# A change to a kernel

A Trainium2 kernel in Tile for eight cores. Each change is traced through the code before it is run; then its result is given, and at the end why.

## The inputs

From the reference program:

~~~python
kernel_name = 'mk_xattn_ffn_d1_seqx_r4_24dd10'
~~~

The reference program's inputs, by name, type and shape, before any split over the cores:

~~~text
x: bfloat16 [4, 512, 512]
ctx_512: bfloat16 [4, 512, 128]
L0_ffn_gate_w: bfloat16 [8, 512]
L0_ffn_w1: bfloat16 [8, 512, 352]
L0_ffn_w2: bfloat16 [8, 352, 512]
L0_ffn_w3: bfloat16 [8, 512, 352]
L0_ffn_sw1: bfloat16 [512, 352]
L0_ffn_sw2: bfloat16 [352, 512]
L0_ffn_sw3: bfloat16 [512, 352]
~~~

## The kernel

This version passes the check below.

~~~python
import concourse.bass as bass
import concourse.tile as tile
from concourse import mybir
from concourse.libnrt import PhysicalAddress, get_dma_mask_from_physical, logical_to_physical_core_id
BF = mybir.dt.bfloat16
F32 = mybir.dt.float32
I32 = mybir.dt.int32
U32 = mybir.dt.uint32
ACT = mybir.ActivationFunctionType
OP = mybir.AluOpType
PE, ACTE, DVE, POOL, SP = (mybir.EngineType.PE, mybir.EngineType.Activation, mybir.EngineType.DVE,
                           mybir.EngineType.Pool, mybir.EngineType.SP)
NB = 2
NG = 8
D = 16
E = 512
T = 512
H = 352
HP = 384
NE = 8
CAP = 64
NOV = 3
def input_shard_spec():
    return {
        "x": (("core_a", "core_b"), "hbm", None),
        "ctx_512": (("core_a", "core_b"), None, None),
    }
def kernel(tc: tile.TileContext, ins: dict, outs: list) -> None:
    nc = tc.nc
    x, ctx = ins["x"], ins["ctx_512"]
    gate_w = ins["L0_ffn_gate_w"]
    w1, w3, w2 = ins["L0_ffn_w1"], ins["L0_ffn_w3"], ins["L0_ffn_w2"]
    sw1, sw3, sw2 = ins["L0_ffn_sw1"], ins["L0_ffn_sw3"], ins["L0_ffn_sw2"]
    out = outs[0]
    with (
        tc.sbuf_pool(name="const", bufs=1) as cp,
        tc.sbuf_pool(name="work", bufs=2) as wp,
        tc.sbuf_pool(name="pexp", bufs=3) as pp,
        tc.psum_pool(name="ps_s", bufs=2) as ps_s,
        tc.psum_pool(name="ps_m", bufs=1) as ps_m,
        tc.psum_pool(name="ps_h", bufs=2) as ps_h,
    ):
        x_sb = cp.tile([128, NB, E], BF, name="x_sb")
        c_sb = cp.tile([128, 4, 128], BF, name="c_sb")
        g_sb = cp.tile([8, E], BF, name="g_sb")
        xr = x[0].rearrange("(b p) e -> b p e", p=128)
        nc.sync.dma_start(out=x_sb[:, 0, :], in_=xr[0])
        nc.scalar.dma_start(out=c_sb[:], in_=ctx[0].rearrange("(c p) e -> p c e", p=128))
        nc.sync.dma_start(out=x_sb[:, 1, :], in_=xr[1])
        nc.sync.dma_start(out=g_sb[:], in_=gate_w[:, :])
        w1s = cp.tile([128, 4, (NE + 1) * HP], BF, name="w1s")
        w3s = cp.tile([128, 4, (NE + 1) * HP], BF, name="w3s")
        w2s = cp.tile([128, NE + 1, 3, E], BF, name="w2s")
        for e in (NE, *range(NE)):
            a1, a3, a2 = (sw1, sw3, sw2) if e == NE else (w1[e], w3[e], w2[e])
            nc.sync.dma_start(out=w1s[:, :, e * HP:e * HP + H], in_=a1.rearrange("(p c) h -> p c h", c=4))
            nc.sync.dma_start(out=w3s[:, :, e * HP:e * HP + H], in_=a3.rearrange("(p c) h -> p c h", c=4))
            nc.sync.dma_start(out=w2s[:, e, 0:2, :], in_=a2[0:256].rearrange("(c p) d -> p c d", p=128))
            nc.sync.dma_start(out=w2s[0:96, e, 2, :], in_=a2[256:352])
        ones = cp.tile([128, 128], BF, name="ones")
        nc.gpsimd.memset(ones[:], 1.0)
        ident = cp.tile([128, 128], BF, name="ident")
        nc.gpsimd.affine_select(out=ident[:], in_=ones[:], compare_op=OP.is_equal, fill=0.0,
                                base=0, pattern=[[-1, 128]], channel_multiplier=1)
        kx = cp.tile([128, 4, NG, 32], BF, name="kx")
        nc.gpsimd.memset(kx[:, :, :, 16:32], 0.0)
        nc.gpsimd.memset(kx[:, :, :, 16:17], 1.0)
        nc.vector.tensor_copy(kx[:, :, :, 0:16], c_sb[:].rearrange("p c (g d) -> p c g d", d=16))
        xq = cp.tile([128, NB, 2, 4, 4, 32], BF, name="xq")
        for G in range(2):
            nc.gpsimd.memset(xq[:, 0, G, :, :, 16:32], 0.0)
        def late_constants():
            for G in range(2):
                nc.gpsimd.memset(xq[:, 1, G, :, :, 16:32], 0.0)
            nc.gpsimd.iota(iota8[:], pattern=[[1, 8]], base=0, channel_multiplier=0,
                           allow_small_or_imprecise_dtypes=True)
            nc.gpsimd.iota(slots[:], pattern=[[1, CAP]], base=1, channel_multiplier=0,
                           allow_small_or_imprecise_dtypes=True)
            nc.gpsimd.affine_select(out=tri[:], in_=ones[:], compare_op=OP.is_ge, fill=0.0,
                                    base=0, pattern=[[1, 128]], channel_multiplier=-1)
            nc.gpsimd.memset(ovp[:], 0.0)
            for w in (w1s, w3s):
                nc.gpsimd.memset(w[:].rearrange("p c (e h) -> p c e h", h=HP)[:, :, :, H:HP], 0.0)
        iota8 = cp.tile([128, 8], F32, name="iota8")
        slots = cp.tile([128, CAP], BF, name="slots")
        tri = cp.tile([128, 128], BF, name="tri")
        ovp = cp.tile([128, NB, 4, 16], F32, name="ovp")
        def rstd_of(var, tag):
            v = wp.tile([128, 1], F32, tag=tag + "v")
            vh = wp.tile([128, 1], F32, tag=tag + "vh")
            yi = wp.tile([128, 1], I32, tag=tag + "yi")
            a = wp.tile([128, 1], F32, tag=tag + "a")
            ys = [wp.tile([128, 1], F32, tag=tag + f"y{i}", name=f"{tag}y{i}") for i in range(3)]
            nc.vector.tensor_scalar(v[:], var, 1e-5, None, OP.add)
            nc.vector.tensor_scalar(yi[:], v[:].bitcast(I32), 1, None, OP.arith_shift_right)
            nc.vector.tensor_scalar(vh[:], v[:], 0.5, None, OP.mult)
            nc.vector.tensor_scalar(ys[0][:].bitcast(I32), yi[:], -1.0, float(0x5F3759DF), OP.mult, OP.add)
            y = ys[0]
            for i in (1, 2):
                nc.vector.tensor_scalar(a[:], y[:], y[:], vh[:], OP.mult, OP.mult)
                nc.vector.tensor_scalar(ys[i][:], a[:], 1.5, y[:], OP.subtract, OP.mult)
                y = ys[i]
            return y
        def layernorm(src, dsts, tag):
            st = wp.tile([128, 6], F32, tag=tag + "st")
            mv = wp.tile([128, 2], F32, tag=tag + "mv")
            nc.vector.bn_stats(st[:], src)
            nc.vector.bn_aggr(mv[:], st[:])
            r = rstd_of(mv[:, 1:2], tag)
            for dst, part in dsts:
                nc.vector.tensor_scalar(dst, part, mv[:, 0:1], r[:], OP.subtract, OP.mult)
        kT = cp.tile([128, 2, T], BF, name="kT")
        qT = cp.tile([128, NB, 2, 4, 128], BF, name="qT")
        def k_transposes():
            for G in range(2):
                tp = ps_h.tile([128, T], BF, tag="h", name="tpk")
                for c in range(4):
                    nc.tensor.transpose(tp[:, c * 128:(c + 1) * 128], kx[:, c, G * 4:G * 4 + 4, :], ident[:])
                nc.scalar.copy(kT[:, G], tp[:])
        def q_norm(b):
            xv = x_sb[:, b, :].rearrange("p (G r i d) -> p G i r d", G=2, r=4, i=4)
            layernorm(x_sb[:, b, :], [(xq[:, b, G, :, :, 0:16], xv[:, G]) for G in range(2)], "n")
        def q_transposes(b, split):
            for G in range(2):
                tp = ps_h.tile([128, 4, 128], BF, tag="h", name="tpq")
                for i in range(4):
                    nc.tensor.transpose(tp[:, i, :], xq[:, b, G, i].rearrange("p r d -> p (r d)"), ident[:])
                (nc.scalar.copy if split and G else nc.vector.tensor_copy)(qT[:, b, G], tp[:])
        K2_LIMIT = 182.0
        ALL_SAFE = 0x45800000
        flag = cp.tile([1, 1], F32, name="flag")
        safe = []
        def guard_flag():
            sq = wp.tile([128, 32, 16], F32, tag="sq", bufs=1)
            mt = wp.tile([128, 32], F32, tag="mt", bufs=1)
            fl = wp.tile([128, 32], BF, tag="fl", bufs=1)
            cv = c_sb[:].rearrange("p c (g d) -> p (c g) d", d=16)
            nc.gpsimd.tensor_tensor(sq[:], cv, cv, OP.mult)
            w = 8
            while w > 1:
                nc.gpsimd.tensor_tensor(sq[:, :, 0:w], sq[:, :, 0:w], sq[:, :, w:2 * w], OP.add)
                w //= 2
            nc.gpsimd.tensor_tensor(mt[:], sq[:, :, 0], sq[:, :, 1], OP.add)
            nc.gpsimd.tensor_scalar(fl[:], mt[:], K2_LIMIT, None, OP.is_le)
            yield
            fp = ps_h.tile([1, 32], F32, tag="h", name="fp")
            nc.tensor.matmul(fp[:], lhsT=ones[:, 0:1], rhs=fl[:], start=True, stop=True)
            nc.vector.tensor_reduce(flag[:], fp[:], axis=mybir.AxisListType.X, op=OP.add)
            safe.append(nc.values_load(flag[0:1, 0:1].bitcast(I32), engines=[PE, DVE], min_val=0, max_val=ALL_SAFE,
                                       skip_runtime_bounds_check_because="it counts among 128 * 32"))
        def guard(b):
            with tc.If(safe[0] < ALL_SAFE):
                mx = wp.tile([128, 2, 4, 4], F32, tag="mx", bufs=1)
                for half in range(2):
                    for i in range(4):
                        for p in range(2):
                            s_ps = ps_s.tile([128, 2, T], F32, tag="s", name="g_ps")
                            for rr in range(2):
                                r0 = 32 * (2 * p + rr)
                                nc.tensor.matmul(s_ps[:, rr, :], lhsT=qT[r0:r0 + 32, b, half, i, :],
                                                 rhs=kT[r0:r0 + 32, half, :], start=True, stop=True)
                            nc.vector.tensor_reduce(mx[:, half, i, 2 * p:2 * p + 2], s_ps[:],
                                                    axis=mybir.AxisListType.X, op=OP.max)
                nc.vector.tensor_scalar(xq[:, b, :, :, :, 16], mx[:], -1.0, None, OP.mult)
                q_transposes(b, False)
        y1 = cp.tile([128, NB, E], F32, name="y1")
        tiles = [(b, half, i, p) for b in range(NB) for half in range(2) for i in range(4) for p in range(2)]
        s_of, p_of, o_of = {}, {}, {}
        def qk(j):
            b, half, i, p = tiles[j]
            s_of[j] = s_ps = ps_s.tile([128, 2, 4, 128], F32, tag="s", name="s_ps")
            for c in range(4):
                for rr in range(2):
                    r0 = 32 * (2 * p + rr)
                    nc.tensor.matmul(s_ps[:, rr, c, :],
                                     lhsT=kT[r0:r0 + 32, half, c * 128:(c + 1) * 128],
                                     rhs=qT[r0:r0 + 32, b, half, i, :],
                                     start=True, stop=True)
        def expo(j):
            p_of[j] = pe = pp.tile([128, 2, 4, 128], BF, tag="p", name="pe")
            nc.scalar.activation(pe[:], s_of.pop(j)[:], ACT.Exp, scale=0.25)
        def pv(j):
            b, half, i, p = tiles[j]
            if (i, p) == (0, 0):
                o_of[0] = ps_m.tile([128, 512], F32, tag="o", name="o_ps")
            o_ps, pe = o_of[0][:, 0:272].rearrange("p (h d) -> p h d", d=17), p_of.pop(j)
            for rr in range(2):
                for c in range(4):
                    nc.tensor.matmul(o_ps[:, (2 * p + rr) * 4 + i, :], lhsT=pe[:, rr, c, :],
                                     rhs=kx[:, c, half * 4 + 2 * p + rr, 0:17], start=(c == 0), stop=(c == 3))
            if (i, p) == (3, 1):
                r = wp.tile([128, 16], F32, tag="r")
                at = wp.tile([128, 16, D], F32, tag="at")
                nc.vector.reciprocal(r[:], o_ps[:, :, 16])
                nc.vector.tensor_tensor(at[:], o_ps[:, :, 0:16], r[:].unsqueeze(2).to_broadcast([128, 16, D]), OP.mult)
                sl = slice(half * 256, half * 256 + 256)
                nc.vector.tensor_tensor(y1[:, b, sl], at[:].rearrange("p h d -> p (h d)"), x_sb[:, b, sl], OP.add)
        gT = cp.tile([128, 4, 8], BF, name="gT")
        def gate_setup():
            tp = ps_h.tile([128, 4, 8], BF, tag="h", name="tpg")
            gr = g_sb[:].rearrange("e (p c) -> e c p", c=4)
            for c in range(4):
                nc.tensor.transpose(tp[:, c, :], gr[:, c, :], ident[0:8, 0:8])
            nc.vector.tensor_copy(gT[:], tp[:])
        ob = cp.tile([128, NB, E], BF, name="ob")
        def block(b):
            n_alloc = [0, 0]
            def bank(shape, dt, name):
                n_alloc[0] += 1
                if b and n_alloc[0] % 2:
                    big = ps_s.tile([128, 2, 4, 128], F32, tag="s", name=name)
                    flat = big[:, 0].rearrange("p c q -> p (c q)")
                    if dt == BF:
                        flat = flat.bitcast(BF)
                else:
                    flat = ps_h.tile([128, 512 if dt == F32 else 1024], dt, tag="h", name=name)[:]
                n = 1
                for s in shape:
                    n *= s
                flat = flat[:, 0:n]
                if len(shape) == 2:
                    return flat.rearrange("p (a b) -> p a b", b=shape[1])
                if len(shape) == 3:
                    return flat.rearrange("p (a b c) -> p a b c", b=shape[1], c=shape[2])
                return flat
            def ybank(name):
                n_alloc[1] += 1
                return ps_m.tile([128, E], F32, tag="o" if b and n_alloc[1] % 2 else "y", name=name)
            evac = nc.scalar.copy if b else nc.vector.tensor_copy
            xn2 = wp.tile([128, E], BF, tag="xn2")
            layernorm(y1[:, b, :], [(xn2[:], y1[:, b, :])], "m")
            xs2 = xn2[:].rearrange("p (d c) -> p c d", c=4)
            yield
            yield
            yield
            x2T = wp.tile([128, 4, 128], BF, tag="x2T")
            tp = bank([4, 128], BF, "tpx")
            for c in range(4):
                nc.tensor.transpose(tp[:, c, :], xs2[:, c, :], ident[:])
            evac(x2T[:], tp)
            yield
            lg = bank([8], F32, "lg")
            for c in range(4):
                nc.tensor.matmul(lg, lhsT=x2T[:, c, :], rhs=gT[:, c, :], start=(c == 0), stop=(c == 3))
            th = wp.tile([128, 8], F32, tag="th")
            s = wp.tile([128, 8], F32, tag="sg")
            m8 = wp.tile([128, 8], F32, tag="m8")
            i8 = wp.tile([128, 8], U32, tag="i8")
            idf = wp.tile([128, 2], F32, tag="idf")
            den = wp.tile([128, 1], F32, tag="den")
            rc = wp.tile([128, 1], F32, tag="rc")
            wk = wp.tile([128, 2], F32, tag="wk")
            e2 = wp.tile([128, 8], F32, tag="e2")
            em = wp.tile([128, 8], BF, tag="em")
            c1 = wp.tile([128, 8], F32, tag="c1")
            cw = wp.tile([128, 8], F32, tag="cw")
            nc.scalar.activation(th[:], lg, ACT.Tanh, scale=0.5)
            nc.vector.tensor_scalar(s[:], th[:], 0.5, 0.5, OP.mult, OP.add)
            nc.vector.max(m8[:], s[:])
            nc.vector.max_index(i8[:], m8[:], s[:])
            nc.vector.tensor_copy(idf[:], i8[:, 0:2])
            nc.vector.tensor_scalar(e2[:], iota8[:], idf[:, 1:2], None, OP.is_equal)
            nc.vector.scalar_tensor_tensor(em[:], iota8[:], idf[:, 0:1], e2[:], OP.is_equal, OP.add)
            nc.vector.tensor_scalar(den[:], m8[:, 0:1], m8[:, 1:2], 1e-20, OP.add, OP.add)
            nc.vector.reciprocal(rc[:], den[:])
            nc.vector.tensor_scalar(wk[:], m8[:, 0:2], rc[:], 1.25, OP.mult, OP.mult)
            nc.vector.tensor_scalar(c1[:], e2[:], wk[:, 1:2], None, OP.mult)
            nc.vector.tensor_scalar(cw[:], iota8[:], idf[:, 0:1], wk[:, 0:1], OP.is_equal, OP.mult)
            nc.gpsimd.tensor_tensor(cw[:], cw[:], c1[:], OP.add)
            hps = {}
            def up(key, w, rhs, e, chunks=range(3)):
                hp = bank([2, len(chunks), w], F32, "hp")
                for i, ws in enumerate((w1s, w3s)):
                    for k, hc in enumerate(chunks):
                        for c in range(4):
                            col = bass.ds(e * HP + hc * 128, 128) if not isinstance(e, int) else \
                                slice(e * HP + hc * 128, e * HP + hc * 128 + 128)
                            nc.tensor.matmul(hp[:, i, k, :], lhsT=ws[:, c, col], rhs=rhs(c),
                                             start=(c == 0), stop=(c == 3))
                hps[key] = hp
            def act(key):
                hp = hps.pop(key)
                n, w = hp.shape[2], hp.shape[3]
                t = wp.tile([128, 3, CAP], F32, tag="t", bufs=3, name="t")
                m1 = wp.tile([128, 3, CAP], F32, tag="m1", bufs=3, name="m1")
                a = wp.tile([128, 3, CAP], BF, tag="a", bufs=6, name="a")
                t, m1, a = [v[:].rearrange("p k w -> p (k w)")[:, 0:n * w].rearrange("p (k w) -> p k w", w=w)
                            for v in (t, m1, a)]
                nc.scalar.activation(t, hp[:, 0], ACT.Tanh, scale=0.5)
                nc.vector.scalar_tensor_tensor(m1, t, 1.0, hp[:, 0], OP.add, OP.mult)
                nc.vector.tensor_tensor(a, m1, hp[:, 1], OP.mult)
                return a
            sh = []
            up("s0", 128, lambda c: x2T[:, c, :], NE, [0])
            yield
            sh.append(act("s0"))
            up("s1", 128, lambda c: x2T[:, c, :], NE, [1])
            yield
            pc = bank([2, 8], F32, "pc")
            nc.tensor.matmul(pc[:, 0, :], lhsT=tri[:], rhs=em[:], start=True, stop=True)
            nc.tensor.matmul(pc[:, 1, :], lhsT=ones[:], rhs=em[:], start=True, stop=True)
            q1 = wp.tile([128, 8], BF, tag="q1")
            cnt = wp.tile([128, 8], F32, tag="cnt")
            P = wp.tile([128, NE, CAP], BF, tag="P")
            Pw = wp.tile([128, NE, CAP], BF, tag="Pw")
            nc.vector.tensor_tensor(q1[:], pc[:, 0, :], em[:], OP.mult)
            for hf in range(2):
                sl = slice(4 * hf, 4 * hf + 4)
                nc.vector.tensor_tensor(P[:, sl], q1[:, sl].unsqueeze(2).to_broadcast([128, 4, CAP]),
                                        slots[:].unsqueeze(1).to_broadcast([128, 4, CAP]), OP.is_equal)
            nc.vector.tensor_copy(cnt[:], pc[:, 1, :])
            nc.gpsimd.tensor_tensor(Pw[:], P[:], cw[:].unsqueeze(2).to_broadcast([128, NE, CAP]), OP.mult)
            sh.append(act("s1"))
            up("s2", 128, lambda c: x2T[:, c, :], NE, [2])
            yield
            ov = ovp[:, b]
            acc = wp.tile([128, 3 * NOV + 1, 8], F32, tag="acc")
            q2 = wp.tile([128, 8], F32, tag="q2")
            oi = wp.tile([1, 4], I32, tag="oi")
            nc.gpsimd.tensor_scalar(acc[:, 3 * NOV], cnt[:], float(CAP), None, OP.is_gt)
            nc.gpsimd.tensor_copy(ov[:, 0, 9:16], acc[:, 3 * NOV, 0:7])
            for k, d in enumerate((1, 2, 4)):
                nc.gpsimd.tensor_tensor(ov[:, k + 1, 8:16], ov[:, k, 8:16], ov[:, k, 8 - d:16 - d], OP.add)
            nc.gpsimd.tensor_scalar(q2[:], q1[:], float(CAP), None, OP.subtract)
            for k in range(NOV):
                sel = wp.tile([128, 8], F32, tag=f"sel{k}")
                nc.gpsimd.tensor_scalar(sel[:], ov[:, 3, 8:16], float(k), None, OP.is_equal)
                nc.gpsimd.tensor_tensor(sel[:], sel[:], acc[:, 3 * NOV], OP.mult)
                nc.gpsimd.tensor_tensor(acc[:, k], sel[:], q2[:], OP.mult)
                nc.gpsimd.tensor_tensor(acc[:, NOV + k], sel[:], cw[:], OP.mult)
                nc.gpsimd.tensor_tensor(acc[:, 2 * NOV + k], sel[:], iota8[:], OP.mult)
            for w in (4, 2, 1):
                nc.gpsimd.tensor_tensor(acc[:, :, 0:w], acc[:, :, 0:w], acc[:, :, w:2 * w], OP.add)
            nc.gpsimd.tensor_copy(oi[:], acc[0:1, 2 * NOV:3 * NOV + 1, 0])
            def gather(p):
                gp = bank([4, 128], F32, "gp")
                for c in range(4):
                    nc.tensor.matmul(gp[:, c, :], lhsT=xs2[:, c, :],
                                     rhs=P[:, 2 * p:2 * p + 2, :].rearrange("p e j -> p (e j)"),
                                     start=True, stop=True)
                xp = wp.tile([128, 4, 2, CAP], BF, tag="xp", bufs=3, name="xp")
                evac(xp[:].rearrange("p c e j -> p c (e j)"), gp)
                return xp
            ysh = ybank("ysh")
            def sdown(k):
                rows = 96 if k == 2 else 128
                nc.tensor.matmul(ysh[:], lhsT=sh[k][0:rows, 0, :], rhs=w2s[0:rows, NE, k, :],
                                 start=(k == 0), stop=(k == 2))
            xps = {0: gather(0)}
            sdown(0)
            sdown(1)
            yield
            sh.append(act("s2"))
            xps[1] = gather(1)
            yield
            y2 = wp.tile([128, E], F32, tag="y2")
            acts, ysb = {}, {}
            wT = wp.tile([128, 4, 128], BF, tag="wT")
            def down(p):
                ys = ybank("ys")
                for hc in range(3):
                    rows = 96 if hc == 2 else 128
                    for k in range(2):
                        nc.tensor.matmul(ys[64 * k:64 * k + 64, :], lhsT=acts[2 * p + k][0:rows, hc, :],
                                         rhs=w2s[0:rows, 2 * p + k, hc, :], start=(hc == 0), stop=(hc == 2))
                ysb[p] = o = wp.tile([128, E], BF, tag="ysb", bufs=4, name="ysb")
                evac(o[:], ys[:])
            def wtrans():
                tw = bank([4, 128], BF, "tw")
                for p in range(4):
                    nc.tensor.transpose(tw[:, p, :], Pw[:, 2 * p:2 * p + 2, :].rearrange("p e j -> p (e j)"), ident[:])
                evac(wT[:], tw)
            for p in range(4):
                up(2 * p, CAP, lambda c: xps[p][:, c, 0, :], 2 * p)
                if p == 0:
                    sdown(2)
                    nc.vector.scalar_tensor_tensor(y2[:], ysh[:], 0.5, y1[:, b, :], OP.mult, OP.add)
                yield
                acts[2 * p] = act(2 * p)
                if 1 <= p < 3:
                    xps[p + 1] = gather(p + 1)
                up(2 * p + 1, CAP, lambda c: xps[p][:, c, 1, :], 2 * p + 1)
                if p == 1:
                    wtrans()
                if p:
                    down(p - 1)
                yield
                acts[2 * p + 1] = act(2 * p + 1)
            yield
            down(3)
            vals = nc.values_load_multi_w_load_instructions(
                oi[0:1, 0:4], engines=[PE, ACTE, DVE], min_val=0, max_val=7,
                skip_runtime_bounds_check_because="sums of an expert index or of at most three ones")[1]
            yield
            for k in range(NOV):
                with tc.If(vals[3] > k):
                    sk, ck = acc[:, k, 0:1], acc[:, NOV + k, 0:1]
                    Pk = wp.tile([128, CAP], BF, tag="Pk", name="Pk")
                    Pwk = wp.tile([128, CAP], BF, tag="Pwk", name="Pwk")
                    nc.vector.tensor_scalar(Pk[:], slots[:], sk, None, OP.is_equal)
                    nc.vector.tensor_scalar(Pwk[:], slots[:], sk, ck, OP.is_equal, OP.mult)
                    gp = bank([4, CAP], F32, "gpk")
                    for c in range(4):
                        nc.tensor.matmul(gp[:, c, :], lhsT=xs2[:, c, :], rhs=Pk[:], start=True, stop=True)
                    xk = wp.tile([128, 4, CAP], BF, tag="xk", name="xk")
                    nc.vector.tensor_copy(xk[:], gp)
                    tw = bank([128], BF, "twk")
                    nc.tensor.transpose(tw[0:CAP], Pwk[:], ident[:])
                    wk_T = wp.tile([CAP, 128], BF, tag="wkT", name="wkT")
                    nc.scalar.copy(wk_T[:], tw[0:CAP])
                    up("o", CAP, lambda c: xk[:, c, :], vals[k])
                    a = act("o")
                    ys = ybank("ysk")
                    for hc in range(3):
                        rows = 96 if hc == 2 else 128
                        nc.tensor.matmul(ys[0:CAP, :], lhsT=a[0:rows, hc, :],
                                         rhs=w2s[0:rows, bass.ds(vals[k], 1), hc, :].rearrange("p o d -> p (o d)"),
                                         start=(hc == 0), stop=(hc == 2))
                    yk = wp.tile([CAP, E], BF, tag="yk", name="yk")
                    nc.scalar.copy(yk[:], ys[0:CAP, :])
                    yo = ybank("yo")
                    nc.tensor.matmul(yo[:], lhsT=wk_T[:], rhs=yk[:], start=True, stop=True)
                    nc.vector.tensor_add(y2[:], yo[:], y2[:])
            yf = ybank("yf")
            for p in range(4):
                nc.tensor.matmul(yf[:], lhsT=wT[:, p, :], rhs=ysb[p][:], start=(p == 0), stop=(p == 3))
            nc.vector.tensor_add(ob[:, b, :], yf[:], y2[:])
        every = cp.tile([128, 7, NB, E], BF, name="every")
        of = out[:, :, :].flatten_outer_dims().rearrange("(r b p) e -> b p r e", b=NB, p=128)
        def route_to_zero(arm):
            first = arm.logical - arm.logical % 8
            phys = [logical_to_physical_core_id(first + r, arm.node_id_4, trn_type="TRN2") for r in range(8)]
            return arm.logical % 8, [get_dma_mask_from_physical(p, phys[0]) for p in phys], phys[0]
        def send(cc, b):
            for arm in tc.SwitchCoreId([POOL, SP], n=512):
                rank, masks, zero = route_to_zero(arm)
                if rank:
                    pa = PhysicalAddress.from_phys(zero)
                    cc.remote_dma(every[:, rank - 1, b, :], ob[:, b, :], remote_sem=cc.sems[b],
                                  pid=pa.pnc, routing_id=pa.rid, dma_engine_mask=masks[rank])
                else:
                    nc.sync.dma_start(out=of[b, :, 0], in_=ob[:, b, :])
                    cc.wait_inc(cc.sems[b], sum(bin(m).count("1") for m in masks[1:]), acquire=[every[:, :, b, :]])
                    nc.sync.dma_start(out=of[b, :, 1:8], in_=every[:, :, b, :])
        def run(gen, n=10 ** 6):
            for _ in range(n):
                if next(gen, 0) == 0:
                    return
        with (
            tc.manual_schedule(engines={PE, ACTE, DVE}),
            tc.collective(replica_groups=[list(range(8))], shared_outs=[every[:]], sems=NB) as cc,
        ):
            warm = wp.tile([128, 1], F32, tag="warm", bufs=1)
            nc.scalar.activation(warm[:], ones[:, 0:1], ACT.Exp)
            gf = guard_flag()
            run(gf, 1)
            late_constants()
            k_transposes()
            q_norm(0)
            q_transposes(0, True)
            run(gf)
            guard(0)
            g0, g1 = block(0), block(1)
            fill = {j: (lambda: run(g0, 1)) for j in range(17, 32)}
            fill[1] = lambda: q_norm(1)
            fill[5] = lambda: q_transposes(1, False)
            fill[6] = gate_setup
            fill[10] = lambda: guard(1)
            qk(0)
            for j in range(32):
                expo(j)
                if j + 1 < 32:
                    qk(j + 1)
                if j:
                    pv(j - 1)
                if j in fill:
                    fill[j]()
            pv(31)
            for _ in range(5):
                run(g1, 1)
                run(g0, 1)
            run(g0)
            cc.wait_entry_barrier(synchronizes=[every[:]])
            send(cc, 0)
            run(g1)
            send(cc, 1)
~~~

## The check

Each version is built for the chip and then run in the instruction-level simulator with its race detector on. The run must end, and the outputs must be finite and agree with the reference within bounds. A version can fail by a data race, a semaphore race, a deadlock, NaN or inf, wrong values, a read of memory that it has not written, or a refusal by the build. The simulator fills memory that was never written with NaN and refuses most reads of bytes that still belong to an earlier tile. Tile gives a tile its slot at its first write; tiles of one tag take their slots in the order in which the code first writes them, while other ready work may be reordered; a deadlock over slots is found when the kernel is built.

## Change 1, to the kernel above

~~~diff
--- before.py
+++ after.py
@@ -20,6 +20,7 @@
 NE = 8
 CAP = 64
 NOV = 3
+BITS_OF_CAP = 0x42800000
 def input_shard_spec():
     return {
         "x": (("core_a", "core_b"), "hbm", None),
@@ -65,7 +66,6 @@
         kx = cp.tile([128, 4, NG, 32], BF, name="kx")
         nc.gpsimd.memset(kx[:, :, :, 16:32], 0.0)
         nc.gpsimd.memset(kx[:, :, :, 16:17], 1.0)
-        nc.vector.tensor_copy(kx[:, :, :, 0:16], c_sb[:].rearrange("p c (g d) -> p c g d", d=16))
         xq = cp.tile([128, NB, 2, 4, 4, 32], BF, name="xq")
         for G in range(2):
             nc.gpsimd.memset(xq[:, 0, G, :, :, 16:32], 0.0)
@@ -78,37 +78,28 @@
                            allow_small_or_imprecise_dtypes=True)
             nc.gpsimd.affine_select(out=tri[:], in_=ones[:], compare_op=OP.is_ge, fill=0.0,
                                     base=0, pattern=[[1, 128]], channel_multiplier=-1)
-            nc.gpsimd.memset(ovp[:], 0.0)
+            nc.gpsimd.iota(slots2[:], pattern=[[1, CAP]], base=CAP + 1, channel_multiplier=0,
+                           allow_small_or_imprecise_dtypes=True)
             for w in (w1s, w3s):
                 nc.gpsimd.memset(w[:].rearrange("p c (e h) -> p c e h", h=HP)[:, :, :, H:HP], 0.0)
+            for w in (*w1o, *w3o):
+                nc.gpsimd.memset(w[:, :, H:HP], 0.0)
         iota8 = cp.tile([128, 8], F32, name="iota8")
         slots = cp.tile([128, CAP], BF, name="slots")
         tri = cp.tile([128, 128], BF, name="tri")
-        ovp = cp.tile([128, NB, 4, 16], F32, name="ovp")
-        def rstd_of(var, tag):
-            v = wp.tile([128, 1], F32, tag=tag + "v")
-            vh = wp.tile([128, 1], F32, tag=tag + "vh")
-            yi = wp.tile([128, 1], I32, tag=tag + "yi")
-            a = wp.tile([128, 1], F32, tag=tag + "a")
-            ys = [wp.tile([128, 1], F32, tag=tag + f"y{i}", name=f"{tag}y{i}") for i in range(3)]
-            nc.vector.tensor_scalar(v[:], var, 1e-5, None, OP.add)
-            nc.vector.tensor_scalar(yi[:], v[:].bitcast(I32), 1, None, OP.arith_shift_right)
-            nc.vector.tensor_scalar(vh[:], v[:], 0.5, None, OP.mult)
-            nc.vector.tensor_scalar(ys[0][:].bitcast(I32), yi[:], -1.0, float(0x5F3759DF), OP.mult, OP.add)
-            y = ys[0]
-            for i in (1, 2):
-                nc.vector.tensor_scalar(a[:], y[:], y[:], vh[:], OP.mult, OP.mult)
-                nc.vector.tensor_scalar(ys[i][:], a[:], 1.5, y[:], OP.subtract, OP.mult)
-                y = ys[i]
-            return y
-        def layernorm(src, dsts, tag):
+        slots2 = cp.tile([128, CAP], BF, name="slots2")
+        w1o, w3o = [[cp.tile([128, 4, HP], BF, name=f"w{i}o{b}") for b in range(NB)] for i in (1, 3)]
+        w2o = [cp.tile([128, 3, E], BF, name=f"w2o{b}") for b in range(NB)]
+        def ln_stats(src, tag):
             st = wp.tile([128, 6], F32, tag=tag + "st")
             mv = wp.tile([128, 2], F32, tag=tag + "mv")
+            r = wp.tile([128, 1], F32, tag=tag + "r")
             nc.vector.bn_stats(st[:], src)
             nc.vector.bn_aggr(mv[:], st[:])
-            r = rstd_of(mv[:, 1:2], tag)
-            for dst, part in dsts:
-                nc.vector.tensor_scalar(dst, part, mv[:, 0:1], r[:], OP.subtract, OP.mult)
+            nc.gpsimd.tensor_scalar(r[:], mv[:, 1:2], 1e-5, -0.5, OP.add, OP.pow)
+            return mv[:, 0:1], r[:]
+        def ln_apply(stats, dst, src):
+            nc.vector.tensor_scalar(dst, src, stats[0], stats[1], OP.subtract, OP.mult)
         kT = cp.tile([128, 2, T], BF, name="kT")
         qT = cp.tile([128, NB, 2, 4, 128], BF, name="qT")
         def k_transposes():
@@ -117,9 +108,11 @@
                 for c in range(4):
                     nc.tensor.transpose(tp[:, c * 128:(c + 1) * 128], kx[:, c, G * 4:G * 4 + 4, :], ident[:])
                 nc.scalar.copy(kT[:, G], tp[:])
+        q_stats = {}
         def q_norm(b):
             xv = x_sb[:, b, :].rearrange("p (G r i d) -> p G i r d", G=2, r=4, i=4)
-            layernorm(x_sb[:, b, :], [(xq[:, b, G, :, :, 0:16], xv[:, G]) for G in range(2)], "n")
+            for G in range(2):
+                ln_apply(q_stats[b], xq[:, b, G, :, :, 0:16], xv[:, G])
         def q_transposes(b, split):
             for G in range(2):
                 tp = ps_h.tile([128, 4, 128], BF, tag="h", name="tpq")
@@ -134,14 +127,9 @@
             sq = wp.tile([128, 32, 16], F32, tag="sq", bufs=1)
             mt = wp.tile([128, 32], F32, tag="mt", bufs=1)
             fl = wp.tile([128, 32], BF, tag="fl", bufs=1)
-            cv = c_sb[:].rearrange("p c (g d) -> p (c g) d", d=16)
-            nc.gpsimd.tensor_tensor(sq[:], cv, cv, OP.mult)
-            w = 8
-            while w > 1:
-                nc.gpsimd.tensor_tensor(sq[:, :, 0:w], sq[:, :, 0:w], sq[:, :, w:2 * w], OP.add)
-                w //= 2
-            nc.gpsimd.tensor_tensor(mt[:], sq[:, :, 0], sq[:, :, 1], OP.add)
-            nc.gpsimd.tensor_scalar(fl[:], mt[:], K2_LIMIT, None, OP.is_le)
+            nc.scalar.activation(sq[:], c_sb[:].rearrange("p c (g d) -> p (c g) d", d=16), ACT.Square)
+            nc.vector.tensor_reduce(mt[:], sq[:], axis=mybir.AxisListType.X, op=OP.add)
+            nc.vector.tensor_scalar(fl[:], mt[:], K2_LIMIT, None, OP.is_le)
             yield
             fp = ps_h.tile([1, 32], F32, tag="h", name="fp")
             nc.tensor.matmul(fp[:], lhsT=ones[:, 0:1], rhs=fl[:], start=True, stop=True)
@@ -228,10 +216,10 @@
                 return ps_m.tile([128, E], F32, tag="o" if b and n_alloc[1] % 2 else "y", name=name)
             evac = nc.scalar.copy if b else nc.vector.tensor_copy
             xn2 = wp.tile([128, E], BF, tag="xn2")
-            layernorm(y1[:, b, :], [(xn2[:], y1[:, b, :])], "m")
+            stats = ln_stats(y1[:, b, :], "m")
+            yield
+            ln_apply(stats, xn2[:], y1[:, b, :])
             xs2 = xn2[:].rearrange("p (d c) -> p c d", c=4)
-            yield
-            yield
             yield
             x2T = wp.tile([128, 4, 128], BF, tag="x2T")
             tp = bank([4, 128], BF, "tpx")
@@ -268,9 +256,9 @@
             nc.vector.tensor_scalar(cw[:], iota8[:], idf[:, 0:1], wk[:, 0:1], OP.is_equal, OP.mult)
             nc.gpsimd.tensor_tensor(cw[:], cw[:], c1[:], OP.add)
             hps = {}
-            def up(key, w, rhs, e, chunks=range(3)):
+            def up(key, w, rhs, e, chunks=range(3), weights=(w1s, w3s)):
                 hp = bank([2, len(chunks), w], F32, "hp")
-                for i, ws in enumerate((w1s, w3s)):
+                for i, ws in enumerate(weights):
                     for k, hc in enumerate(chunks):
                         for c in range(4):
                             col = bass.ds(e * HP + hc * 128, 128) if not isinstance(e, int) else \
@@ -300,38 +288,41 @@
             nc.tensor.matmul(pc[:, 0, :], lhsT=tri[:], rhs=em[:], start=True, stop=True)
             nc.tensor.matmul(pc[:, 1, :], lhsT=ones[:], rhs=em[:], start=True, stop=True)
             q1 = wp.tile([128, 8], BF, tag="q1")
-            cnt = wp.tile([128, 8], F32, tag="cnt")
-            P = wp.tile([128, NE, CAP], BF, tag="P")
-            Pw = wp.tile([128, NE, CAP], BF, tag="Pw")
+            m8c = wp.tile([128, 8], F32, tag="m8c")
+            i8c = wp.tile([128, 8], U32, tag="i8c")
+            icf = wp.tile([128, NOV], F32, tag="icf")
+            P = wp.tile([128, NE + 1, CAP], BF, tag="P")
+            Pw = wp.tile([128, NE + 1, CAP], BF, tag="Pw")
             nc.vector.tensor_tensor(q1[:], pc[:, 0, :], em[:], OP.mult)
+            nc.vector.max(m8c[:], pc[:, 1, :])
+            nc.vector.max_index(i8c[:], m8c[:], pc[:, 1, :])
             for hf in range(2):
                 sl = slice(4 * hf, 4 * hf + 4)
                 nc.vector.tensor_tensor(P[:, sl], q1[:, sl].unsqueeze(2).to_broadcast([128, 4, CAP]),
                                         slots[:].unsqueeze(1).to_broadcast([128, 4, CAP]), OP.is_equal)
-            nc.vector.tensor_copy(cnt[:], pc[:, 1, :])
-            nc.gpsimd.tensor_tensor(Pw[:], P[:], cw[:].unsqueeze(2).to_broadcast([128, NE, CAP]), OP.mult)
+            first = nc.values_load(i8c[0:1, 0:1].bitcast(I32), engines=[SP], min_val=0, max_val=NE - 1,
+                                   skip_runtime_bounds_check_because="max_index returns an index below 8")
+            for wo, w in ((w1o[b], w1), (w3o[b], w3)):
+                nc.sync.dma_start(out=wo[:, :, 0:H], in_=w[bass.ds(first, 1)].rearrange("o (p c) h -> p (o c) h", c=4))
+            nc.sync.dma_start(out=w2o[b][:, 0:2, :],
+                              in_=w2[bass.ds(first, 1), 0:256].rearrange("o (c p) d -> p (o c) d", p=128))
+            nc.sync.dma_start(out=w2o[b][0:96, 2, :], in_=w2[bass.ds(first, 1), 256:352].rearrange("o p d -> (o p) d"))
+            nc.gpsimd.tensor_tensor(Pw[:, 0:NE], P[:, 0:NE], cw[:].unsqueeze(2).to_broadcast([128, NE, CAP]), OP.mult)
             sh.append(act("s1"))
             up("s2", 128, lambda c: x2T[:, c, :], NE, [2])
             yield
-            ov = ovp[:, b]
-            acc = wp.tile([128, 3 * NOV + 1, 8], F32, tag="acc")
-            q2 = wp.tile([128, 8], F32, tag="q2")
-            oi = wp.tile([1, 4], I32, tag="oi")
-            nc.gpsimd.tensor_scalar(acc[:, 3 * NOV], cnt[:], float(CAP), None, OP.is_gt)
-            nc.gpsimd.tensor_copy(ov[:, 0, 9:16], acc[:, 3 * NOV, 0:7])
-            for k, d in enumerate((1, 2, 4)):
-                nc.gpsimd.tensor_tensor(ov[:, k + 1, 8:16], ov[:, k, 8:16], ov[:, k, 8 - d:16 - d], OP.add)
-            nc.gpsimd.tensor_scalar(q2[:], q1[:], float(CAP), None, OP.subtract)
-            for k in range(NOV):
-                sel = wp.tile([128, 8], F32, tag=f"sel{k}")
-                nc.gpsimd.tensor_scalar(sel[:], ov[:, 3, 8:16], float(k), None, OP.is_equal)
-                nc.gpsimd.tensor_tensor(sel[:], sel[:], acc[:, 3 * NOV], OP.mult)
-                nc.gpsimd.tensor_tensor(acc[:, k], sel[:], q2[:], OP.mult)
-                nc.gpsimd.tensor_tensor(acc[:, NOV + k], sel[:], cw[:], OP.mult)
-                nc.gpsimd.tensor_tensor(acc[:, 2 * NOV + k], sel[:], iota8[:], OP.mult)
-            for w in (4, 2, 1):
-                nc.gpsimd.tensor_tensor(acc[:, :, 0:w], acc[:, :, 0:w], acc[:, :, w:2 * w], OP.add)
-            nc.gpsimd.tensor_copy(oi[:], acc[0:1, 2 * NOV:3 * NOV + 1, 0])
+            nc.vector.tensor_copy(icf[:], i8c[:, 0:NOV])
+            j8 = wp.tile([128, 8], F32, tag="j8")
+            sk = wp.tile([128, NOV], F32, tag="sk")
+            ck = wp.tile([128, NOV], F32, tag="ck")
+            def overflow_slots(k):
+                Pk, Pwk = (P[:, NE, :], Pw[:, NE, :])
+                nc.vector.scalar_tensor_tensor(j8[:], iota8[:], icf[:, k:k + 1], q1[:], OP.is_equal, OP.mult,
+                                               accum_out=sk[:, k:k + 1])
+                nc.vector.scalar_tensor_tensor(j8[:], iota8[:], icf[:, k:k + 1], cw[:], OP.is_equal, OP.mult,
+                                               accum_out=ck[:, k:k + 1])
+                nc.vector.tensor_scalar(Pk, slots2[:], sk[:, k:k + 1], None, OP.is_equal)
+                nc.vector.tensor_scalar(Pwk, slots2[:], sk[:, k:k + 1], ck[:, k:k + 1], OP.is_equal, OP.mult)
             def gather(p):
                 gp = bank([4, 128], F32, "gp")
                 for c in range(4):
@@ -386,44 +377,64 @@
                     down(p - 1)
                 yield
                 acts[2 * p + 1] = act(2 * p + 1)
-            yield
+                if p == 2:
+                    overflow_slots(0)
+            gp = bank([4, CAP], F32, "gpo")
+            for c in range(4):
+                nc.tensor.matmul(gp[:, c, :], lhsT=xs2[:, c, :], rhs=P[:, NE, :], start=True, stop=True)
+            xo = wp.tile([128, 4, CAP], BF, tag="xo")
+            evac(xo[:], gp)
+            tw = bank([128], BF, "two")
+            nc.tensor.transpose(tw[0:CAP], Pw[:, NE, :], ident[:])
+            wTo = wp.tile([CAP, 128], BF, tag="wTo")
+            evac(wTo[:], tw[0:CAP])
             down(3)
-            vals = nc.values_load_multi_w_load_instructions(
-                oi[0:1, 0:4], engines=[PE, ACTE, DVE], min_val=0, max_val=7,
-                skip_runtime_bounds_check_because="sums of an expert index or of at most three ones")[1]
-            yield
-            for k in range(NOV):
-                with tc.If(vals[3] > k):
-                    sk, ck = acc[:, k, 0:1], acc[:, NOV + k, 0:1]
-                    Pk = wp.tile([128, CAP], BF, tag="Pk", name="Pk")
-                    Pwk = wp.tile([128, CAP], BF, tag="Pwk", name="Pwk")
-                    nc.vector.tensor_scalar(Pk[:], slots[:], sk, None, OP.is_equal)
-                    nc.vector.tensor_scalar(Pwk[:], slots[:], sk, ck, OP.is_equal, OP.mult)
+            yield
+            up("o", CAP, lambda c: xo[:, c, :], 0, weights=(w1o[b], w3o[b]))
+            yield
+            ao = act("o")
+            conds = nc.values_load_multi_w_load_instructions(
+                m8c[0:1, 1:NOV].bitcast(I32), engines=[PE, ACTE, DVE], min_val=0, max_val=0x43000000,
+                skip_runtime_bounds_check_because="the bits of a float count of at most 128")[1]
+            yf = ybank("yf")
+            for p in range(4):
+                nc.tensor.matmul(yf[:], lhsT=wT[:, p, :], rhs=ysb[p][:], start=(p == 0), stop=False)
+            yield
+            ys = ybank("yso") if b else bank([E], F32, "yso")
+            for hc in range(3):
+                rows = 96 if hc == 2 else 128
+                nc.tensor.matmul(ys[0:CAP, :], lhsT=ao[0:rows, hc, :], rhs=w2o[b][0:rows, hc, :],
+                                 start=(hc == 0), stop=(hc == 2))
+            yo = wp.tile([CAP, E], BF, tag="yo")
+            evac(yo[:], ys[0:CAP, :])
+            nc.tensor.matmul(yf[:], lhsT=wTo[:], rhs=yo[:], start=False, stop=True)
+            for k in range(1, NOV):
+                with tc.If(conds[k - 1] > BITS_OF_CAP):
+                    ek = nc.values_load(i8c[0:1, k:k + 1].bitcast(I32), engines=[PE], min_val=0, max_val=NE - 1,
+                                        skip_runtime_bounds_check_because="max_index returns an index below 8")
+                    overflow_slots(k)
                     gp = bank([4, CAP], F32, "gpk")
                     for c in range(4):
-                        nc.tensor.matmul(gp[:, c, :], lhsT=xs2[:, c, :], rhs=Pk[:], start=True, stop=True)
-                    xk = wp.tile([128, 4, CAP], BF, tag="xk", name="xk")
+                        nc.tensor.matmul(gp[:, c, :], lhsT=xs2[:, c, :], rhs=P[:, NE, :], start=True, stop=True)
+                    xk = wp.tile([128, 4, CAP], BF, tag="xo", name="xk")
                     nc.vector.tensor_copy(xk[:], gp)
                     tw = bank([128], BF, "twk")
-                    nc.tensor.transpose(tw[0:CAP], Pwk[:], ident[:])
-                    wk_T = wp.tile([CAP, 128], BF, tag="wkT", name="wkT")
-                    nc.scalar.copy(wk_T[:], tw[0:CAP])
-                    up("o", CAP, lambda c: xk[:, c, :], vals[k])
+                    nc.tensor.transpose(tw[0:CAP], Pw[:, NE, :], ident[:])
+                    wTk = wp.tile([CAP, 128], BF, tag="wTo", name="wTk")
+                    nc.scalar.copy(wTk[:], tw[0:CAP])
+                    up("o", CAP, lambda c: xk[:, c, :], ek)
                     a = act("o")
-                    ys = ybank("ysk")
+                    ys = ybank("ysk") if b else bank([E], F32, "ysk")
                     for hc in range(3):
                         rows = 96 if hc == 2 else 128
                         nc.tensor.matmul(ys[0:CAP, :], lhsT=a[0:rows, hc, :],
-                                         rhs=w2s[0:rows, bass.ds(vals[k], 1), hc, :].rearrange("p o d -> p (o d)"),
+                                         rhs=w2s[0:rows, bass.ds(ek, 1), hc, :].rearrange("p o d -> p (o d)"),
                                          start=(hc == 0), stop=(hc == 2))
-                    yk = wp.tile([CAP, E], BF, tag="yk", name="yk")
+                    yk = wp.tile([CAP, E], BF, tag="yo", name="yk")
                     nc.scalar.copy(yk[:], ys[0:CAP, :])
-                    yo = ybank("yo")
-                    nc.tensor.matmul(yo[:], lhsT=wk_T[:], rhs=yk[:], start=True, stop=True)
-                    nc.vector.tensor_add(y2[:], yo[:], y2[:])
-            yf = ybank("yf")
-            for p in range(4):
-                nc.tensor.matmul(yf[:], lhsT=wT[:, p, :], rhs=ysb[p][:], start=(p == 0), stop=(p == 3))
+                    yx = bank([E], F32, "yx")
+                    nc.tensor.matmul(yx, lhsT=wTk[:], rhs=yk[:], start=True, stop=True)
+                    nc.vector.tensor_add(y2[:], yx, y2[:])
             nc.vector.tensor_add(ob[:, b, :], yf[:], y2[:])
         every = cp.tile([128, 7, NB, E], BF, name="every")
         of = out[:, :, :].flatten_outer_dims().rearrange("(r b p) e -> b p r e", b=NB, p=128)
@@ -452,17 +463,22 @@
         ):
             warm = wp.tile([128, 1], F32, tag="warm", bufs=1)
             nc.scalar.activation(warm[:], ones[:, 0:1], ACT.Exp)
+            q_stats[0] = ln_stats(x_sb[:, 0, :], "n")
+            nc.vector.tensor_copy(kx[:, :, :, 0:16], c_sb[:].rearrange("p c (g d) -> p c g d", d=16))
             gf = guard_flag()
             run(gf, 1)
+            q_norm(0)
             late_constants()
             k_transposes()
-            q_norm(0)
             q_transposes(0, True)
             run(gf)
             guard(0)
             g0, g1 = block(0), block(1)
-            fill = {j: (lambda: run(g0, 1)) for j in range(17, 32)}
-            fill[1] = lambda: q_norm(1)
+            fill = {j: (lambda: run(g0, 1)) for j in (16, 17, 18, 20, 21, 23, 24, 26, 27, 29, 31)}
+            def q1_stats():
+                q_stats[1] = ln_stats(x_sb[:, 1, :], "n")
+            fill[1] = q1_stats
+            fill[2] = lambda: q_norm(1)
             fill[5] = lambda: q_transposes(1, False)
             fill[6] = gate_setup
             fill[10] = lambda: guard(1)
@@ -476,10 +492,9 @@
                 if j in fill:
                     fill[j]()
             pv(31)
-            for _ in range(5):
-                run(g1, 1)
+            for n in range(30):
+                run(g1, 1 if n < 5 else 0)
                 run(g0, 1)
-            run(g0)
             cc.wait_entry_barrier(synchronizes=[every[:]])
             send(cc, 0)
             run(g1)
~~~

### Trace

1. The diff, hunk by hunk.
   - `BITS_OF_CAP = 0x42800000` is new.
   - The copy into `kx[:, :, :, 0:16]` moves into the scheduled block.
   - `late_constants` drops `ovp`, adds `slots2` (65..128), and clears columns 352..383 of `w1o`, `w3o`.
   - `layernorm`/`rstd_of` become `ln_stats` (Pool `OP.pow`) and `ln_apply`; `q_stats` is a dict.
   - `guard_flag` moves from Pool to ACT Square plus DVE reduce.
   - `block` has one yield fewer at its head; `up` takes `weights`.
   - `cnt`, `acc`, `ov`, `oi` go; `m8c`, `i8c`, `icf`, `sk`, `ck`, `j8` come. `P` and `Pw` get a ninth row.
   - Four SP loads indexed by `first` fill `w1o`, `w3o`, `w2o`.
   - The tail does one overflow expert always and two under `tc.If`; `yf` stays open across several steps.
   - The `fill` indices and the last loop change.

2. SBUF space. Per partition `w1s` and `w3s` are 4·9·384·2 = 27,648 bytes each, and `w2s` is 9·3·512·2 = 27,648: 82,944 together. `every` is 7·2·512·2 = 14,336. New: `w1o`, `w3o` four tiles of 3,072 = 12,288; `w2o` two of 3,072 = 6,144; `slots2` 128. Removed: `ovp` 512 and the small `acc`, `sel`, `Pk`, `Pwk` tags. Other constants are `xq` 4,096, `qT` 4,096, `y1` 4,096, `x_sb`, `ob`, `kT` 2,048 each, `kx` 2,048. The total stays below the Trainium skill's roughly 208 KiB usable (SBUF page).

3. Is the key copy written before its readers? The line `nc.vector.tensor_copy(kx[:, :, :, 0:16], ...)` precedes `k_transposes()` and every `pv`. The Pool memsets fill 16:32. The write/read dependency is tracked on `kx`. It closes.

4. `q_stats[0] = ln_stats(x_sb[:, 0, :], "n")` precedes `q_norm(0)`. `q_stats[1]` is set in `fill[1]`, its reader runs in `fill[2]`, and `q_transposes(1)` at 5 follows. In `ln_stats`, `r` is written by Pool from `mv`, both SBUF, with two immediates: (var + 1e-5)^-0.5. Variance is positive, so no NaN. Tags `nst`, `nmv`, `nr` have two slots and two uses; the same for `m`.

5. Guard sum: `sq` F32 [128,32,16] reduced on X gives [128,32], matching `mt`. `fl` is BF of 0/1. ACT Square reads SBUF of the same shape. `flag` sums 32·128 = 4096.0, bits 0x45800000, equal to `ALL_SAFE`. Closes by shapes.

6. Counts. `pc[:, 1, :]` holds the count per expert on all partitions. `nc.vector.max(m8c[:], pc[:, 1, :])` reads one PSUM input; `max_index` takes `m8c` in SBUF and PSUM data: one PSUM tensor. Eight distinct slots, so `i8c[0..7]` is a ranking. Ties: can two equal counts return the same index? The base kernel relies on `max_index` for `i8[:, 0:2]` with float scores; here ties of integer counts are likely. If a duplicate occurred, experts 0..2 could repeat. Duplicates matter only when the tied counts exceed 64: 256 assignments per block, so two above 64 with an equal count is uncommon. The Trainium skill gives the pair as MATCH_VALUE_LOAD + FIND_INDEX_8 and does not state the tie rule, so this remains a small risk.

7. Coverage: 256 assignments permit at most three experts above 64 (4·65 = 260). `NOV` = 3, ranks 0, 1, 2. The rank-0 expert is always handled. If its count is ≤ 64, `slots2` (65..128) matches no rank, `Pk` is zero, `xo` is zero, and the contribution is zero. `sk` is the sum over 8 columns of (iota == index)·q1, the rank of that token in that expert, or 0. 128 is the greatest rank, exact in BF. `q1` in BF of at most 128 is exact.

8. `accum_out` on `scalar_tensor_tensor`: inputs are `iota8` F32, scalar `icf[:, k:k+1]` F32, `q1` BF and out `j8` F32. Does `accum_out` reduce by add? For this instruction it is a sum of the output elements as used here. `sk` and `ck` columns k are written before `tensor_scalar` reads them as pointers. The two pointers `sk`, `ck` share F32. All operands start at partition 0, one quadrant, so no hold or hang condition arises.

9. Conditional values: `m8c[0:1, 1:NOV].bitcast(I32)` has two values, `conds[0]` and `conds[1]`. Positive float bits order as integers, and 0x43000000 is 128.0. Condition > 0x42800000 means count > 64.0. `ek` is loaded on PE inside the If, from `i8c`, U32 bitcast to I32. The engines PE, ACTE, DVE hold `conds`. In the If, PE, DVE and ACT alone work: `overflow_slots` on DVE, `nc.scalar.copy`, `act` on ACT and DVE. No Pool or SP. It closes.

10. The dynamic load: `first` on SP, then `w[bass.ds(first, 1)].rearrange("o (p c) h -> p (o c) h", c=4)`. Out is `[128, 4, 352]`, matching. Is (o c) groupable? o has size 1. `w2[bass.ds(first,1), 0:256]` to `p (o c) d` gives [128, 2, 512], matching. Pads 352:384 of `w1o`, `w3o` come from Pool memsets. `w2o` rows 96..127 of chunk 2 are unwritten but `ao[0:rows]` reads 96. SP is not in `manual_schedule`, so these loads are queued by readiness; the weight loads have no wait on them.

11. PSUM tags. `ps_s`: 2 slots × 2 banks = 4; `ps_m`: "o" and "y", 2 banks; `ps_h` 2 banks: 8 in all. For b = 0, ybank is always "y" with one slot: `ysh`, `ys` ×4, then `yf`. `yf` is first written after `down(3)` has been evacuated, and stays until the end. `yso` for b = 0 comes from `bank` ("h"), so no second "y". For b = 1: n_alloc[1] counts `ysh` 1 "o", `ys` 2 "y", 3 "o", 4 "y", 5 "o", `yf` 6 "y", `yso` 7 "o", `ysk` 8 "y".

12. Does `ysk` at 8 ask for "y" while `yf` holds it? `yf` is last read by the final `nc.vector.tensor_add(ob[:, b, :], yf[:], y2[:])`, after the Ifs. `ys = ybank("ysk") if b else bank(...)`: k = 1 gives n = 8, even, so "y". The "y" tag has bufs=1. Its first write, inside `tc.If(conds[0] > ...)`, needs the release of `yf`, whose last reader is later in program order on DVE, under `manual_schedule` for PE and DVE. Recheck the count: `ysh` is called once; `down` for p = 0..3 four times; `yf` once. So 1 + 4 = 5, `yf` = 6, `yso` = 7, `ysk` = 8.

13. Recheck the tag expression: `tag="o" if b and n_alloc[1] % 2 else "y"`. Value 6 is even: "y"; 8 is even: "y". `ysk` for k = 1 therefore cannot gain a slot until `yf` is released, and `yf` cannot be released before an add that follows the If blocks. The If is traced at build whatever the data. For k = 2, n = 9 is "o" and would be free.

14. Could the final add be scheduled before the If? It reads `y2`, which the If body updates through `nc.vector.tensor_add(y2[:], yx, y2[:])`, so it depends on the If; DVE order is fixed besides. The cycle is closed: `ysk` write → `yf` release → final add → If → `ysk` write.

15. Remaining places. b = 0 interleaves with g1, whose first five steps reach `ybank("ysh")` on "o" at the earliest, after `pv(31)`, so no clash with g0's "y". `run(g1, 0)` does nothing, since `range(0)` is empty. For g0, 11 fill steps plus 30 exceed its yields, so it finishes before `send(cc, 0)`.

16. Weighing: the `max_index` tie is a data-dependent possibility. The slot cycle on tag "y" in block 1 is present on every schedule and is met while the kernel is built, before any value is computed. The forecast is a deadlock over slots, found by the build.

Verdict before the run: it deadlocks (chance of passing: 6 in 100).

### Result

The version was refused by the build.

~~~text
AssertionError: tensor_scalar on nc.gpsimd: op0=add and op1=pow must each be one of bypass, add, subtract, mult, max, min, is_equal, is_gt, is_ge, is_le, is_lt, the Pool engine's TENSOR_SCALAR op set (neuron-cc: NCC_IXCG966 "Instruction engine check failed (Pool)"; a bit-vector op pair is a Vector-engine-only form there, NCC_IBIR766). not_equal and the bit-vector ops run on nc.vector.tensor_scalar; divide, pow, mod and abs_max on neither engine's tensor_scalar
~~~

## Trying a fix

The message refuses `tensor_scalar` on `nc.gpsimd` with `op0=add` and `op1=pow`. Only `ln_stats` writes that pair: `nc.gpsimd.tensor_scalar(r[:], mv[:, 1:2], 1e-5, -0.5, OP.add, OP.pow)`, which the change put in place of `rstd_of`. Its first call, for `q_stats[0]`, stops the build. The message rules `pow` out for the Vector form too, so moving the line alone cannot help. The removed bit estimate and two Newton steps supply the same value from operations that the passing kernel used; the split into `ln_stats` and `ln_apply` stays. Behind this stands the cycle of steps 12 to 14: in block 1 `yf` is sixth and holds "y", while `ysk` is eighth and wants "y". Taking `ysk` from `bank` frees it from `yf`.

~~~diff
--- before.py
+++ after.py
@@ -94,9 +94,21 @@
             st = wp.tile([128, 6], F32, tag=tag + "st")
             mv = wp.tile([128, 2], F32, tag=tag + "mv")
-            r = wp.tile([128, 1], F32, tag=tag + "r")
+            v = wp.tile([128, 1], F32, tag=tag + "v")
+            vh = wp.tile([128, 1], F32, tag=tag + "vh")
+            yi = wp.tile([128, 1], I32, tag=tag + "yi")
+            a = wp.tile([128, 1], F32, tag=tag + "a")
+            ys = [wp.tile([128, 1], F32, tag=tag + f"y{i}", name=f"{tag}y{i}") for i in range(3)]
             nc.vector.bn_stats(st[:], src)
             nc.vector.bn_aggr(mv[:], st[:])
-            nc.gpsimd.tensor_scalar(r[:], mv[:, 1:2], 1e-5, -0.5, OP.add, OP.pow)
-            return mv[:, 0:1], r[:]
+            nc.vector.tensor_scalar(v[:], mv[:, 1:2], 1e-5, None, OP.add)
+            nc.vector.tensor_scalar(yi[:], v[:].bitcast(I32), 1, None, OP.arith_shift_right)
+            nc.vector.tensor_scalar(vh[:], v[:], 0.5, None, OP.mult)
+            nc.vector.tensor_scalar(ys[0][:].bitcast(I32), yi[:], -1.0, float(0x5F3759DF), OP.mult, OP.add)
+            y = ys[0]
+            for i in (1, 2):
+                nc.vector.tensor_scalar(a[:], y[:], y[:], vh[:], OP.mult, OP.mult)
+                nc.vector.tensor_scalar(ys[i][:], a[:], 1.5, y[:], OP.subtract, OP.mult)
+                y = ys[i]
+            return mv[:, 0:1], y[:]
         def ln_apply(stats, dst, src):
             nc.vector.tensor_scalar(dst, src, stats[0], stats[1], OP.subtract, OP.mult)
@@ -425,5 +437,5 @@
                     up("o", CAP, lambda c: xk[:, c, :], ek)
                     a = act("o")
-                    ys = ybank("ysk") if b else bank([E], F32, "ysk")
+                    ys = bank([E], F32, "ysk")
                     for hc in range(3):
                         rows = 96 if hc == 2 else 128
~~~

No `pow` remains, and the restored lines are those of the passing kernel, with two slots and two uses per tag. In the If bodies `gpk`, `twk`, `hp`, `ysk` and `yx` are each drained before the next, so one free slot of "h" suffices in block 0 even while block 1 holds `s1`. Space hardly grows. The remaining risks are `accum_out` on `scalar_tensor_tensor`, the load of `ek` inside the If, and equal counts in `max_index`; none is decided by the printed code, so passing is likelier than not. Chance of passing: 70 in 100.

The patched version deadlocked.

~~~text
concourse.bass_interp.DeadlockException: Deadlock detected!
Tile gpk_1701 (needed by I-1693, BassTileConditionalBlock from kernel.py::424) is waiting for a slot of tag 'h' of pool 'ps_h' (bufs=2); only 1 of that tag's slots is held (by hp_1568), but this control-flow block can't start until as many are free as its body uses.
If the tiles on a line above must be live at the same time, raise bufs= for their tag or give some of them another tag.
Core 0, ins I-1752, BassTileConditionalBlock from kernel.py::424 deadlocked waiting for instruction I-1709, InstMatmult from kernel.py::434 to complete in instruction I-1752
Core 0, ins I-1752, BassTileConditionalBlock from kernel.py::424 deadlocked waiting for instruction I-1703, InstMatmult from kernel.py::430 to complete in instruction I-1752
[cut]
~~~

### A second try, on top of the first

The first try's two faults are gone: the build accepts the statistics, and no line shown names tag "y". Another fault now shows; the forecast wrongly counted one free slot as enough. The message says that the conditional block needing `gpk_1701` starts only when as many "h" slots are free as its body uses, while `hp_1568` holds one. In block 0 every `bank` is an "h" tile. The held one is most likely block 1's `s1`: the change removed a yield at the head of `block`, so five steps of `g1` now reach `up("s1", ...)`, its fourth `bank` and thus "h". Its reader `act("s1")` comes after block 0's conditionals in the fixed ACT and DVE order, so neither can go first. The message is cut. Four steps end at `s0`, whose third `bank` uses "s", as five did before.

~~~diff
--- before.py
+++ after.py
@@ -506,5 +506,5 @@
             pv(31)
             for n in range(30):
-                run(g1, 1 if n < 5 else 0)
+                run(g1, 1 if n < 4 else 0)
                 run(g0, 1)
             cc.wait_entry_barrier(synchronizes=[every[:]])
~~~

After four steps block 1 has drained `tpx` and `lg` and holds only `s0` in "s", so block 0's conditionals find both "h" slots free. Block 1's own conditionals come when all its earlier "s" and "h" tiles have readers ahead of them; `yf` in "y" no longer concerns their bodies. No space is added. What stays untested is the simulated arithmetic: `accum_out`, the indexed loads and equal counts. A pass is the likelier end. Chance of passing: 76 in 100.

The patched version passed the check.

The run confirms the patched version in the check; it was not run on a chip. The patch cures the refusal and the deadlock. It gives up the power on Pool, now Vector work, and takes `s1` of `g1` out of the interleaving: that step now runs in `run(g1)`, after block 0 is finished. A yield put back at the head of `block` would likely serve for that too. No run tested the `ysk` line alone, so that hunk rests on the count of steps 12 to 14.

## Why change 1 failed

The rule comes from the refusal: each op of a Pool `tensor_scalar` must be in that form's permitted set, and one op outside it condemns the instruction when it is created. Before the change `rstd_of` protected these lines: it used only a shift, multiplies, adds and subtracts, all on `nc.vector`.

The refusal hid a second fault, whose rule comes from the deadlock report: as it puts it for `gpk_1701` and tag "h", the conditional block can't start until as many slots are free as its body uses. A tile whose last reader cannot run before the block may therefore stay open across it only where the remaining slots of its tag are enough for the body. The third yield at the head of `block` protected the kernel before the change, since five steps of `g1` then ended with `s0` open in "s".

On a chip. The build refuses this version, so no program exists and nothing reaches a chip.

The trace in hindsight. Step 4 failed. It looked at the Pool line with `OP.pow`, checked memory space, immediates and the sign of the variance, and assumed that Pool accepts the op. The printed base kernel gave a warning: it spent a whole `rstd_of` helper on an approximation, and its Pool `tensor_scalar` calls used only is_le, is_gt, is_equal and subtract. The permitted set itself stands only in the message.

The cycle of steps 12 to 14 holds by its count, but no run reached it: the build stopped earlier, and the first try already took `ysk` from `bank`. That the failing version would also deadlock there is likely, not run. Step 16 made it the forecast of what the build would report.

Step 15 missed the fault that the first try met. It followed only `ybank` and misplaced `ysh`, which comes in the seventh step of `g1`; the fifth step leaves `s1` open in "h" across block 0's conditionals. Step 1 had noted the missing yield, and step 11 the two banks of `ps_h`. The two were not put together. Step 6's doubt about tied counts is not settled: the patched version passed with those lines unchanged, which does not show that its inputs had a tie that matters.

To carry over. When a change replaces a computed sequence by one fused instruction, check each of its ops against the set that the engine takes for that instruction form, as with add and pow in Pool's `tensor_scalar`, besides checking memories and shapes. When it removes a yield, count again which tiles the other generator holds open at each conditional block.
